# A change to a kernel

A Trainium2 kernel in Tile. Each change is traced through the code before it is run; then its result is given, and at the end why.

## The inputs

From the reference program:

~~~python
kernel_name = 'mk_pixart_seq_d2_seqx_r4_8dd993'
~~~

The reference program's inputs, by name, type and shape:

~~~text
x: float32 [16, 256, 256]
cond_1024: float32 [16, 256]
ctx_768: float32 [16, 256, 192]
L0_xcond_ln1_w: float32 [256]
L0_xcond_ln1_b: float32 [256]
L0_xcond_g1_w: float32 [256, 256]
L0_xcond_g1_b: float32 [256]
L0_xcond_b1_w: float32 [256, 256]
L0_xcond_b1_b: float32 [256]
L0_xcond_ln2_w: float32 [256]
L0_xcond_ln2_b: float32 [256]
L0_xcond_g2_w: float32 [256, 256]
L0_xcond_g2_b: float32 [256]
L0_xcond_b2_w: float32 [256, 256]
L0_xcond_b2_b: float32 [256]
L0_xcond_sa_wq: float32 [256, 1024]
L0_xcond_sa_wkv: float32 [256, 2048]
L0_xcond_sa_wo: float32 [1024, 256]
L0_xcond_sa_bo: float32 [256]
L0_xcond_ca_lnc_w: float32 [192]
L0_xcond_ca_lnc_b: float32 [192]
L0_xcond_ca_wq: float32 [256, 1024]
L0_xcond_ca_wkv: float32 [192, 2048]
L0_xcond_ca_wo: float32 [1024, 256]
L0_xcond_ca_bo: float32 [256]
L0_xcond_ff_w1: float32 [256, 1024]
L0_xcond_ff_b1: float32 [1024]
L0_xcond_ff_w2: float32 [1024, 256]
L0_xcond_ff_b2: float32 [256]
L1_xcond_ln1_w: float32 [256]
L1_xcond_ln1_b: float32 [256]
L1_xcond_ln2_w: float32 [256]
L1_xcond_ln2_b: float32 [256]
L1_xcond_ln3_w: float32 [256]
L1_xcond_ln3_b: float32 [256]
L1_xcond_Wqkv: float32 [256, 768]
L1_xcond_bqkv: float32 [768]
L1_xcond_Wos: float32 [256, 256]
L1_xcond_bos: float32 [256]
L1_xcond_Wq: float32 [256, 256]
L1_xcond_bq: float32 [256]
L1_xcond_Wk: float32 [192, 256]
L1_xcond_bk: float32 [256]
L1_xcond_Wv: float32 [192, 256]
L1_xcond_bv: float32 [256]
L1_xcond_Woc: float32 [256, 256]
L1_xcond_boc: float32 [256]
L1_xcond_W1: float32 [256, 1024]
L1_xcond_b1: float32 [1024]
L1_xcond_W2: float32 [1024, 256]
L1_xcond_b2: float32 [256]
L1_xcond_Wmod: float32 [256, 1536]
L1_xcond_bmod: float32 [1536]
~~~

## The kernel

This version passes the check below. Parts that the changes do not touch are left out, as marked.

~~~python
from contextlib import ExitStack
import numpy as np
import concourse.bass as bass
import concourse.tile as tile
from concourse import mybir
from concourse.masks import make_identity
from concourse._compat import with_exitstack
F32 = mybir.dt.float32
I32 = mybir.dt.int32
AF = mybir.ActivationFunctionType
ALU = mybir.AluOpType
AX = mybir.AxisListType
P = 128
N = 256
D = 256
DC = 192
CW = 96
H = 16
EPS = 1e-5
NT = N // P
KC = D // P
SUM_HIGH = 1e15
LEAD_S = 1
S_BANKS = 4
# ... lines 25 to 31 stand in the diff
]
@with_exitstack
def fast(ctx: ExitStack, tc: tile.TileContext, a: dict, out: bass.AP, flag):
    nc = tc.nc
    NB = a["x"].shape[0]
    assert NB >= 5
    const = ctx.enter_context(tc.tile_pool(name="const", bufs=1))
    resid = ctx.enter_context(tc.tile_pool(name="resid", bufs=1))
    wpool = ctx.enter_context(tc.tile_pool(name="wpool", bufs=2))
    work = ctx.enter_context(tc.tile_pool(name="work", bufs=2))
    stat = ctx.enter_context(tc.tile_pool(name="stat", bufs=4))
    psum = ctx.enter_context(tc.tile_pool(name="psum", bufs=2, space=bass.MemoryType.PSUM))
    def ps(shape, name):
        return psum.tile(shape, F32, tag="m", name=name, bufs=2)
    def product(out, lhsT, rhs, start, stop):
        for g in range(4):
            cut = slice(32 * g, 32 * g + 32)
            nc.tensor.matmul(out[cut], lhsT[:, cut], rhs, start=start, stop=stop)
# ... lines 50 to 54 left out
    nc.gpsimd.memset(ones, 1.0)
    pat = const.tile([P, 4, 32], F32, name="pat")
    mask = const.tile([P, 6], F32, name="mask")
    rope = const.tile([P, 3, N], F32, name="rope")
    dram = ctx.enter_context(tc.tile_pool(name="dram", bufs=1, space=bass.MemoryType.DRAM))
    sums_seen = dram.tile([4 * NB, 4, 4, N], F32, name="sums_seen")
    row_of, n_rows = {}, 0
# ... lines 62 to 68 stand in the diff
        return cols[0:w, r + c : r + c + 1]
    xs = []
    def load_x(b):
# ... lines 72 to 78 stand in the diff
    sig = work.tile([NB, D], F32, tag="inv", name="sig")
    nc.scalar.activation(sig, cond, AF.Sigmoid)
    silu = work.tile([NB, D], F32, tag="inv", name="silu")
    nc.vector.tensor_mul(silu, sig, cond)
    condT = const.tile([P, 2, KC, NB], F32, name="condT")
    pc = ps([P, 2, KC, NB], "p_cond")
    for s, src in enumerate((cond, silu)):
        for c in range(KC):
            nc.tensor.transpose(pc[:, s, c, :], src[:, c * P : (c + 1) * P], ident[:NB, :NB])
    nc.vector.tensor_copy(condT, pc)
    pr = ps([P, n_rows], "p_rows")
    nc.tensor.transpose(pr, rows, ident[:n_rows, :n_rows])
    nc.vector.tensor_copy(cols, pr)
    def load_modulation(shift_w, scale_w, name):
        w = wpool.tile([P, KC, 2, D], F32, tag="mod", name=f"mod_{name}", bufs=1)
        nc.sync.dma_start(out=w[:, :, 0, :], in_=shift_w.rearrange("(c p) m -> p c m", p=P))
        nc.sync.dma_start(out=w[:, :, 1, :], in_=scale_w.rearrange("(c p) m -> p c m", p=P))
        return w
# ... lines 97 to 103 stand in the diff
                    nc.tensor.matmul(
                        pm[:, s, m, :], w[:, k, s, m * P : (m + 1) * P], condT[:, which, k, :],
                        start=(k == 0), stop=(k == KC - 1),
                    )
        for m in range(KC):
            one = stat.tile([P, NB], F32, tag="one", name=f"one_{name}_{m}", bufs=2)
            nc.vector.tensor_scalar(one, pm[:, 1, m, :], scale_b(m), 1.0, ALU.add, ALU.add)
            nc.vector.tensor_scalar(factor[:, m, :], one, ln_w(m), None, ALU.mult)
            nc.vector.tensor_scalar(one, one, ln_b(m), None, ALU.mult)
            nc.vector.scalar_tensor_tensor(addend[:, m, :], pm[:, 0, m, :], shift_b(m), one, ALU.add, ALU.add)
# ... lines 114 to 121 left out
    def layer1_modulation(i):
        at = 2 * (i - 1) * D
        w = load_modulation(
            a["L1_xcond_Wmod"][:, at : at + D], a["L1_xcond_Wmod"][:, at + D : at + 2 * D], f"b{i}"
        )
        c = at // P
# ... lines 128 to 131 left out
        )
    def chunked(src, p=P):
        return src.rearrange("(c p) m -> p c m", p=p)
    def broadcast_row(src, tag, name):
        t = wpool.tile([P, D], F32, tag=tag, name=name)
        nc.sync.dma_start(out=t, in_=src.partition_broadcast(P))
        return t
# ... lines 139 to 155 stand in the diff
    def load_layer1_self():
        w = wtile([P, KC, 3 * D], "wkv", "wqkv_b")
        nc.sync.dma_start(out=w, in_=chunked(a["L1_xcond_Wqkv"]))
        wo = wtile([P, KC, D], "wo", "wo_b1")
        nc.sync.dma_start(out=wo, in_=chunked(a["L1_xcond_Wos"]))
        return {"wq": w[:, :, 0:D], "wk": w[:, :, D : 2 * D], "wv": w[:, :, 2 * D :], "wo": wo,
                "bo": broadcast_row(a["L1_xcond_bos"], "bo", "bo_b1"),
                "bv": broadcast_row(a["L1_xcond_bqkv"][2 * D : 3 * D], "bv", "bv_b1"),
                "bq": lambda c: column("L1_xcond_bqkv", c), "bk": lambda c: column("L1_xcond_bqkv", 2 + c)}
# ... lines 165 to 175 stand in the diff
    def load_ffn(w1n, w2n, b1n, b2n, key):
        w1 = wtile([P, KC, 4 * D], "wq", f"w1_{key}")
        w2 = wtile([P, 8, D], "wo", f"w2_{key}")
        nc.sync.dma_start(out=w1, in_=chunked(a[w1n]))
        nc.sync.dma_start(out=w2, in_=chunked(a[w2n]))
        return {"w1": w1, "w2": w2, "b1": b1n, "bo": broadcast_row(a[b2n], "bo", f"bo_{key}")}
    wide_v = []
    def zero_values():
        for i in range(2):
            wide_v.append(work.tile([P, NT, 8, 64], F32, tag="v", name=f"wide_v{i}"))
            nc.gpsimd.memset(wide_v[i], 1.0)
    def normalized(src, width, name):
        st = stat.tile([P, NT, 6], F32, tag="bn", name=f"bn_{name}")
        mv = stat.tile([P, NT, 2], F32, tag="mv", name=f"mv_{name}")
        for t in range(NT):
            nc.vector.bn_stats(st[:, t, :], src[:, t, :])
        for t in range(NT):
            nc.vector.bn_aggr(mv[:, t, :], st[:, t, :])
        ve = stat.tile([P, NT], F32, tag="ve", name=f"ve_{name}")
        nc.vector.tensor_scalar(ve, mv[:, :, 1], EPS, None, ALU.add)
        rstd = stat.tile([P, NT], F32, tag="rstd", name=f"rstd_{name}")
        nc.gpsimd.tensor_tensor(rstd, ve, neg_half, ALU.pow)
        xh = work.tile([P, NT, width], F32, tag="xh", name=f"xh_{name}", bufs=1)
        for t in range(NT):
            nc.vector.tensor_scalar(
                xh[:, t, :], src[:, t, :], mv[:, t, 0:1], rstd[:, t : t + 1], ALU.subtract, ALU.mult
            )
        return xh
    def turn(xh, nb, name):
        blocks = work.tile([P, nb, 2, NT, 32], F32, tag="blocks", name=f"blocks_{name}")
        for t in range(NT):
            nc.vector.transpose(
                blocks[:, :, :, t, :], xh[:, t, :].rearrange("p (c b j) -> p b c j", b=nb, j=32)
            )
        turned = dram.tile([32, nb * 2 * NT, 4, 32], F32, tag="turned", name=f"turned_{name}", bufs=4)
        for g in range(4):
            nc.sync.dma_start(
                out=turned[:, :, g, :],
                in_=blocks[32 * g : 32 * g + 32].rearrange("p b c t j -> p (b c t) j"),
# ... lines 215 to 225 stand in the diff
        dst = work.tile([cw, 2, N], F32, tag=tag, name=name)
        nc.scalar.activation(dst[:, 0, :], pt[:, 0, :], AF.Identity, bias=bias(0), scale=scale(0))
        eng.tensor_scalar(dst[:, 1, :], pt[:, 1, :], scale(1), bias(1), ALU.mult, ALU.add)
        return dst
    ctx_tiles = {}
    def load_ctx(job):
        b, key = job["b"], job["key"]
        if job["layer"] == 0:
            t = work.tile([P, NT, DC], F32, tag="ctx", name=f"ctx_{key}")
# ... lines 235 to 242 stand in the diff
    def add_bias(job):
        x = xs[job["b"]]
        for t in range(NT):
            nc.gpsimd.tensor_tensor(x[:, t, :], x[:, t, :], job["phase"]["w"]["bo"], ALU.add)
# ... lines 247 to 257 stand in the diff
        job["hT"] = hT = affine(
            job.pop("hraw"), P,
            lambda c: factor[:, c, b : b + 1], lambda c: addend[:, c, b : b + 1], "hT", f"hT_{key}",
            nc.vector if b == 0 and job["p"] == 0 else nc.gpsimd,
        )
        if not job["cross"]:
# ... lines 264 to 270 stand in the diff
    def prepare_values(job, part):
        if job["kind"] == "ffn":
            return
        w, key, kT = job["phase"]["w"], job["key"], job["kT"]
        if job["layer"] == 0:
# ... lines 276 to 287 stand in the diff
            job["v"] = wide_v[job["index"] % 2]
            pv = ps([P, NT, D], f"p_v_{key}")
            for t in range(NT):
                for k in range(2):
                    product(pv[:, t, :], kT[:, k, t * P : (t + 1) * P], w["wv"][:, k, :], k == 0, k == 1)
            for t in range(NT):
                nc.vector.tensor_tensor(
                    job["v"][:, t].rearrange("p q (r e) -> p q r e", e=16)[:, :, 0:4:3, :],
# ... lines 296 to 316 stand in the diff
            c = u // 2
            cut = slice(c * P, (c + 1) * P)
            pq = ps([P, 2, N], f"p_qk_{key}_{u}")
            for s, (wt, src) in enumerate(((w["wq"], job["hT"]), (w["wk"], job["kT"]))):
                for k in range(2):
                    product(pq[:, s, :], wt[:, k, cut], src[:, k, :], k == 0, k == 1)
            q = work.tile([P, N], F32, tag="q1", name=f"q_{key}_{u}")
            nc.scalar.activation(q, pq[:, 0, :], AF.Identity, bias=w["bq"](c))
            k1 = work.tile([P, 2, N], F32, tag="k1", name=f"k_{key}_{u}")
            nc.vector.scalar_tensor_tensor(
                k1, pq[:, 1:2, :].to_broadcast([P, 2, N]), w["bk"](c),
                mask[:, 0:2].rearrange("p (e o) -> p e o", o=1).to_broadcast([P, 2, N]), ALU.add, ALU.mult,
            )
            for e in range(2):
# ... lines 331 to 346 stand in the diff
                    )
        prs = []
        for p in range(2):
            pr = work.tile([P, 2, NT, N], F32, tag="pr", name=f"pr_{key}_{u}_{p}", bufs=4)
            nc.scalar.activation(pr, sc[p], AF.Exp, scale=0.125 if job["layer"] == 0 else 0.25)
            prs.append(pr)
        job["pr"][u] = prs
    def stage_t(job, u, p):
        pr = job["pr"][u][p]
        both = work.tile([P, 2, N], F32, tag="both", name=f"both_{job['key']}_{u}_{p}")
        nc.vector.tensor_tensor(both, pr[:, :, 0, :], pr[:, :, 1, :], ALU.add)
        job["both"].setdefault(u, []).extend(both[:, h, :] for h in range(2))
    def stage_o(job, u):
        key, v = job["key"], job["v"]
        prs = job["pr"].pop(u)
        first, last = u == 0, u == 3
        if first and job["layer"] == 0:
            job["sums"] = psum.tile([P, N], F32, tag="sums", name=f"p_sum_{key}", bufs=1)
        if job["layer"] == 0:
            o = psum.tile([P, 2, N], F32, tag="o", name=f"p_o_{key}_{u}", bufs=1)
            for half in range(2):
                for t in range(NT):
                    for h in range(4):
                        at = (4 * u + h) * 64 + 32 * half
                        nc.tensor.matmul(
                            o[32 * h : 32 * h + 32, half, :], v[:, t, at : at + 32], prs[h // 2][:, h % 2, t, :],
                            start=(t == 0), stop=(t == NT - 1),
                        )
        else:
            c, e = u // 2, u % 2
            if e == 0:
                job["po"] = psum.tile([P, 2, N], F32, tag=("o", "sums")[c], name=f"p_o_{key}_{u}", bufs=1)
# ... lines 379 to 385 left out
        if job["layer"] == 0:
            both = job["both"].pop(u)
            for h in range(4):
                nc.tensor.matmul(
                    job["sums"][32 * h : 32 * h + 32, :], pat[:, u, :], both[h], start=first, stop=last
                )
        if job["layer"] == 0:
            raw = work.tile([P, 2, N], F32, tag="part", name=f"raw_{key}_{u}", bufs=6)
            nc.scalar.copy(raw, o)
            job["raw"].append(raw)
        elif e == 1:
            if c == 0:
                job["parts"].append(work.tile([P, 2, N], F32, tag="part", name=f"oT_{key}", bufs=6))
            raw = job["parts"][0][:, c, :]
            nc.scalar.activation(raw, o[:, 0, :], AF.Copy, scale=mask[:, 0:1])
# ... lines 401 to 403 left out
            nc.vector.scalar_tensor_tensor(raw, o[:, 1, :], mask[:, 1:2], raw, ALU.mult, ALU.add)
            if c == 1:
                nc.vector.scalar_tensor_tensor(
                    job["sums"], o[:, 1, :], mask[:, 3:4], job["sums"], ALU.mult, ALU.add
                )
            nc.vector.scalar_tensor_tensor(
                job["sums"], o[:, 0, :], mask[:, 4 + c : 5 + c], job["sums"], ALU.mult, ALU.add
            )
        if last:
            sums = job.pop("sums")
            if job["layer"] == 0:
                r = work.tile([P, N], F32, tag="inv", name=f"inv_{key}")
                rows_of = [slice(32 * h, 32 * h + 4) for h in range(4)]
            else:
                r = sums
                rows_of = [slice(32 * h, 32 * h + 32, 8) for h in range(4)]
# ... lines 420 to 431 left out
    def normalize(job):
        if job["layer"] == 1:
            invert(job)
        key, r = job["key"], job.pop("inv")
        if job["layer"] == 0:
            for u in range(4):
                spread = work.tile([P, 1, N], F32, tag="spread", name=f"spread_{key}_{u}", bufs=3)
                nc.vector.stream_shuffle(spread[:, 0, :], r, [u] * 32)
                part = job["raw"][u]
                nc.gpsimd.tensor_tensor(part, part, spread.to_broadcast([P, 2, N]), ALU.mult)
                job["parts"].append(part)
        else:
            part = job["parts"][0]
            for c in range(2):
                spread = work.tile([P, 1, N], F32, tag="spread", name=f"spread_{key}_{c}", bufs=3)
                nc.vector.stream_shuffle(spread[:, 0, :], r, [16 + 8 * c] * 16 + [8 * c] * 16)
                nc.gpsimd.tensor_tensor(part[:, c, :], part[:, c, :], spread[:, 0, :], ALU.mult)
    def ffn_hidden(job, u):
        w, key = job["phase"]["w"], job["key"]
        ph = ps([P, 2, N], f"p_h_{key}_{u}")
        g = work.tile([P, 2, N], F32, tag="part", name=f"g_{key}_{u}", bufs=6)
        for c in range(2):
            for k in range(KC):
                nc.tensor.matmul(
                    ph[:, c, :], w["w1"][:, k, (2 * u + c) * P : (2 * u + c + 1) * P], job["hT"][:, k, :],
# ... lines 457 to 460 left out
        job["parts"].append(g)
    def finish(job, strips=False):
        b, key, w = job["b"], job["key"], job["phase"]["w"]
        wt = w["w2"] if job["kind"] == "ffn" else w["wo"]
        n = 2 * len(job["parts"])
        py = ps([P, NT, D], f"p_y_{key}")
        for t in range(NT):
            for c in range(n):
                (product if strips else nc.tensor.matmul)(
                    py[:, t, :], job["parts"][c // 2][:, c % 2, t * P : (t + 1) * P], wt[:, c, :],
                    start=(c == 0), stop=(c == n - 1),
                )
        nc.vector.tensor_tensor(xs[b], py, xs[b], ALU.add)
# ... lines 474 to 476 left out
    def look_outside():
        worst = const.tile([P, 2], F32, name="worst")
        every = wtile([P, 4 * NB * 16 * N // P], "wkv", "every")
        nc.sync.dma_start(out=every, in_=sums_seen.rearrange("(p n) h r q -> p (n h r q)", p=4 * NB)
                          .rearrange("p (s m) -> (p s) m", s=P // (4 * NB)))
        nc.vector.tensor_reduce(worst[:, 0:1], every, AX.X, ALU.add)
# ... lines 483 to 485 left out
    def count_outside():
        pw = ps([1, 2], "p_within")
        nc.tensor.matmul(pw, ones, within, start=True, stop=True)
        both = const.tile([1, 2], F32, name="both")
        nc.vector.tensor_copy(both, pw)
        total = const.tile([1, 1], F32, name="total")
        nc.vector.tensor_tensor(total, both[:, 0:1], both[:, 1:2], ALU.add)
        nc.vector.tensor_scalar(flag, total, -1.0, 2.0 * P, ALU.mult, ALU.add)
    phases = [
        {"layer": 0, "kind": "attn", "cross": False, "load": lambda: load_layer0_attention("sa"),
         "mod_load": lambda: layer0_modulation(1)},
        {"layer": 0, "kind": "attn", "cross": True, "load": lambda: load_layer0_attention("ca"), "mod_load": None},
        {"layer": 0, "kind": "ffn", "cross": False, "mod_load": lambda: layer0_modulation(2),
         "load": lambda: load_ffn("L0_xcond_ff_w1", "L0_xcond_ff_w2", "L0_xcond_ff_b1", "L0_xcond_ff_b2", "a")},
        {"layer": 1, "kind": "attn", "cross": False, "load": load_layer1_self, "mod_load": lambda: layer1_modulation(1)},
        {"layer": 1, "kind": "attn", "cross": True, "load": load_layer1_cross, "mod_load": lambda: layer1_modulation(2)},
        {"layer": 1, "kind": "ffn", "cross": False, "mod_load": lambda: layer1_modulation(3),
         "load": lambda: load_ffn("L1_xcond_W1", "L1_xcond_W2", "L1_xcond_b1", "L1_xcond_b2", "b")},
    ]
    def load_phase(p):
        ph = phases[p]
        ph["make_mod"] = ph["mod_load"]() if ph["mod_load"] else lambda: phases[p - 1]["mod"]
        ph["w"] = ph["load"]()
    jobs, units = [], []
# ... lines 510 to 516 stand in the diff
    def keys_ahead(i):
        rotary = i + 2 < len(units) and jobs[units[i + 2][0]]["layer"] == 0 and jobs[units[i + 2][0]]["kind"] == "attn"
        adds = i >= 0 and jobs[units[i][0]]["layer"] == 0 and jobs[units[i][0]]["kind"] == "attn"
        for s in range(2):
            if adds:
                stage_t(jobs[units[i][0]], units[i][1], s)
            if rotary:
                stage_rotary(jobs[units[i + 2][0]], units[i + 2][1], s)
        if i + 3 < len(units):
            j, u = units[i + 3]
            if jobs[j]["kind"] == "attn" and jobs[j]["layer"] == 1:
                stage_a(jobs[j], u)
    def scores_ahead(i):
        if i + 1 < len(units):
            j, u = units[i + 1]
            if jobs[j]["kind"] == "attn":
                stage_s(jobs[j], u)
    load_phase(0)
    for dst, name in ((rope, "rope"), (pat, "pat"), (mask, "mask")):
        nc.sync.dma_start(out=dst, in_=a[name])
    for b in range(1, NB):
# ... lines 538 to 541 left out
    with tc.manual_schedule(engines=engines):
        jobs[0]["hraw"] = ps([P, KC, N], "p_hT")
        xh = normalized(xs[0], D, "first")
        for c in range(KC):
            for t in range(NT):
                nc.tensor.transpose(
                    jobs[0]["hraw"][:, c, t * P : (t + 1) * P], xh[:, t, c * P : (c + 1) * P], ident
                )
        prepare_input(jobs[0])
        add_bias(jobs[0])
        for part in range(2):
            prepare_values(jobs[0], part)
# ... lines 554 to 556 left out
        for job in jobs[1:3]:
            prepare_norm(job)
        prepare_fetch(jobs[1])
        prepare_input(jobs[1])
        for i, (j, u) in enumerate(units):
            job = jobs[j]
            ffn, layer0 = job["kind"] == "ffn", job["layer"] == 0
            prev = jobs[j - 1] if j else None
            nxt = jobs[j + 1] if j + 1 < len(jobs) else None
            after = jobs[j + 2] if j + 2 < len(jobs) else None
            third = jobs[j + 3] if j + 3 < len(jobs) else None
# ... lines 568 to 572 left out
            for job_ahead, layer in ((third, 0), (after, 1)):
                if u == 0 and job_ahead is not None and job_ahead["cross"] and job_ahead["layer"] == layer:
# ... lines 575 to 598 left out
                if layer0 and u == 1 and prev is not None:
                    finish(prev, strips=True)
                if layer0 and u >= 2 and nxt is not None:
                    prepare_values(nxt, u - 2)
                if u == 0 and not layer0 and prev["kind"] == "attn":
                    normalize(prev)
            if u == 3 and after is not None:
# ... lines 606 to 611 stand in the diff
@with_exitstack
def general(ctx: ExitStack, tc: tile.TileContext, a: dict, out: bass.AP):
    nc = tc.nc
    NB = a["x"].shape[0]
    assert NB >= 2
    const = ctx.enter_context(tc.tile_pool(name="const", bufs=1))
    resid = ctx.enter_context(tc.tile_pool(name="resid", bufs=1))
    wpool = ctx.enter_context(tc.tile_pool(name="wpool", bufs=2))
    work = ctx.enter_context(tc.tile_pool(name="work", bufs=2))
    stat = ctx.enter_context(tc.tile_pool(name="stat", bufs=4))
    psum = ctx.enter_context(tc.tile_pool(name="psum", bufs=3, space=bass.MemoryType.PSUM))
    def ps(shape, name):
        return psum.tile(shape, F32, tag="m", name=name, bufs=6 - S_BANKS)
    flip = [0]
    def evacuate(dst, src):
        flip[0] ^= 1
        if flip[0]:
            nc.scalar.copy(dst, src)
        else:
            nc.vector.tensor_copy(dst, src)
# ... lines 632 to 640 left out
    row_of, n_rows = {}, 0
    for name, size, width in [
        ("L0_xcond_ln1_w", D, P), ("L0_xcond_ln1_b", D, P), ("L0_xcond_g1_b", D, P), ("L0_xcond_b1_b", D, P),
        ("L0_xcond_ln2_w", D, P), ("L0_xcond_ln2_b", D, P), ("L0_xcond_g2_b", D, P), ("L0_xcond_b2_b", D, P),
        ("L0_xcond_ff_b1", 4 * D, P), ("L0_xcond_ca_lnc_w", DC, CW), ("L0_xcond_ca_lnc_b", DC, CW),
        ("L1_xcond_ln1_w", D, P), ("L1_xcond_ln1_b", D, P), ("L1_xcond_ln2_w", D, P), ("L1_xcond_ln2_b", D, P),
        ("L1_xcond_ln3_w", D, P), ("L1_xcond_ln3_b", D, P), ("L1_xcond_bmod", 6 * D, P), ("L1_xcond_b1", 4 * D, P),
    ]:
        row_of[name] = (n_rows, size // width, width)
        n_rows += size // width
    head_rows = {"q1": n_rows, "k1": n_rows + 4, "q2": n_rows + 8, "k2": n_rows + 12}
    n_rows += 16
    rows = const.tile([n_rows, P], F32, name="rows")
    nc.gpsimd.memset(rows, 0.0)
    cols = const.tile([P, n_rows], F32, name="cols")
    def load_rows():
        for name, (r, n, w) in row_of.items():
            nc.sync.dma_start(out=rows[r : r + n, 0:w], in_=a[name].rearrange("(r w) -> r w", w=w))
        for key, src in (
            ("q1", a["L1_xcond_bqkv"][0:D]), ("k1", a["L1_xcond_bqkv"][D : 2 * D]),
            ("q2", a["L1_xcond_bq"]), ("k2", a["L1_xcond_bk"]),
        ):
            r = head_rows[key]
            nc.sync.dma_start(
                out=rows[r : r + 4, :].rearrange("r (j e) -> r j e", e=32)[:, :, 0:16],
                in_=src.rearrange("(r j e) -> r j e", r=4, e=16),
            )
    def column(name, c):
        r, _, w = row_of[name]
        return cols[0:w, r + c : r + c + 1]
    cond = const.tile([NB, D], F32, name="cond")
    nc.sync.dma_start(out=cond, in_=a["cond_1024"])
    load_rows()
    rope = const.tile([P, 2, 2, N], F32, name="rope")
    sig = const.tile([NB, D], F32, name="sig")
    nc.scalar.activation(sig, cond, AF.Sigmoid)
    silu = const.tile([NB, D], F32, name="silu")
    nc.vector.tensor_mul(silu, sig, cond)
    condT = const.tile([P, 2, KC, NB], F32, name="condT")
    pc = ps([P, 2, KC, NB], "p_cond")
    for s, src in enumerate((cond, silu)):
        for c in range(KC):
            nc.tensor.transpose(pc[:, s, c, :], src[:, c * P : (c + 1) * P], ident[:NB, :NB])
    nc.vector.tensor_copy(condT, pc)
    pr = ps([P, n_rows], "p_rows")
# ... lines 686 to 692 left out
    def modulation(name, which, w, ln_w, ln_b, shift_b, scale_b):
        factor = const.tile([P, KC, NB], F32, name=f"fac_{name}")
        addend = const.tile([P, KC, NB], F32, name=f"add_{name}")
        pm = ps([P, 2, KC, NB], f"p_mod_{name}")
# ... lines 697 to 717 left out
    def layer1_modulation(i):
        at = 2 * (i - 1) * D
# ... lines 720 to 733 left out
    def chunked(src, p=P):
        return src.rearrange("(c p) m -> p c m", p=p)
# ... lines 736 to 739 left out
    def wtile(shape, tag, name):
        return wpool.tile(shape, F32, tag=tag, name=name)
    def load_layer0_attention(kind):
        pre = f"L0_xcond_{kind}_"
        kp = P if kind == "sa" else CW
        wq = wtile([P, KC, H * 64], "wq", f"wq_{kind}")
        wkv = wtile([kp, 2, 2 * H * 64], "wkv", f"wkv_{kind}")
        wo = wtile([P, 8, D], "wo", f"wo_{kind}")
        for half in range(2):
            cut = slice(half * 512, (half + 1) * 512)
            nc.sync.dma_start(out=wq[:, :, cut], in_=chunked(a[pre + "wq"])[:, :, cut])
            nc.sync.dma_start(out=wkv[:, :, cut], in_=chunked(a[pre + "wkv"], kp)[:, :, cut])
            cut = slice(1024 + half * 512, 1024 + (half + 1) * 512)
# ... lines 753 to 763 left out
    def load_layer1_self():
        raw = wtile([P, KC, 3 * D], "wkv", "wqkv_b")
        nc.sync.dma_start(out=raw, in_=chunked(a["L1_xcond_Wqkv"]))
        wide = wtile([P, 2, KC, H * 32], "wq", "wide_b1")
        spread(wide[:, 0], raw[:, :, 0:D])
        spread(wide[:, 1], raw[:, :, D : 2 * D])
        wo = wtile([P, KC, D], "wo", "wo_b1")
# ... lines 771 to 774 left out
    def load_layer1_cross():
        raw = wtile([P, 3, 2, D], "wkv", "wqkv_c")
# ... lines 777 to 779 left out
        wide = wtile([P, 2, 2, H * 32], "wq", "wide_b2")
        spread(wide[:, 0], raw[:, 0])
        spread(wide[0:CW, 1], raw[0:CW, 1])
        wo = wtile([P, KC, D], "wo", "wo_b2")
# ... lines 784 to 788 left out
        w1 = wtile([P, KC, 4 * D], "wq", f"w1_{key}")
        w2 = wtile([P, 8, D], "wo", f"w2_{key}")
# ... lines 791 to 793 left out
    def normalized(src, width, name):
        st = stat.tile([P, NT, 6], F32, tag="bn", name=f"bn_{name}")
        mv = stat.tile([P, NT, 2], F32, tag="mv", name=f"mv_{name}")
        for t in range(NT):
            nc.vector.bn_stats(st[:, t, :], src[:, t, :])
        for t in range(NT):
            nc.vector.bn_aggr(mv[:, t, :], st[:, t, :])
        ve = stat.tile([P, NT], F32, tag="ve", name=f"ve_{name}")
        nc.vector.tensor_scalar(ve, mv[:, :, 1], EPS, None, ALU.add)
        rstd = stat.tile([P, NT], F32, tag="rstd", name=f"rstd_{name}")
        nc.gpsimd.tensor_tensor(rstd, ve, neg_half, ALU.pow)
        xh = work.tile([P, NT, width], F32, tag="xh", name=f"xh_{name}")
        for t in range(NT):
            nc.vector.tensor_scalar(
                xh[:, t, :], src[:, t, :], mv[:, t, 0:1], rstd[:, t : t + 1], ALU.subtract, ALU.mult
            )
        return xh
# ... lines 811 to 823 left out
    ctx_tiles = {}
# ... lines 825 to 827 left out
        ctx_tiles[job["key"]] = t
    def prepare(job):
        b, key, w = job["b"], job["key"], job["phase"]["w"]
        factor, addend = job["phase"]["mod"]
        xh = normalized(xs[b], D, key)
# ... lines 833 to 840 left out
        kT, kp = hT, P
        if job["cross"]:
            kp = CW
            src = ctx_tiles.pop(key)
            if job["layer"] == 0:
                pt = transposed(normalized(src, DC, f"c{key}"), CW, f"cT_{key}")
                kT = affine(
# ... lines 848 to 850 left out
            else:
                kT = work.tile([CW, 2, N], F32, tag="cT", name=f"cT_{key}")
# ... lines 853 to 855 left out
        if job["layer"] == 0:
            for half in range(2):
                v = work.tile([P, NT, 512], F32, tag="v", name=f"v_{key}_{half}", bufs=3)
                for t in range(NT):
                    pv = ps([P, 512], f"p_v_{key}_{half}_{t}")
# ... lines 861 to 867 left out
        else:
            v = work.tile([P, NT, D], F32, tag="v", name=f"v_{key}", bufs=3)
            pv = ps([P, NT, D], f"p_v_{key}")
# ... lines 871 to 879 left out
    def project(job, chunk):
        w, key = job["phase"]["w"], job["key"]
        pq = ps([P, 2, N], f"p_qk_{key}_{chunk}")
        for s, (wt, src) in enumerate(((w["wq"], job["hT"]), (w["wk"], job["kT"]))):
# ... lines 884 to 889 left out
    def stage_a(job, u):
        key = job["key"]
        if job["layer"] == 0:
            pq = project(job, u)
# ... lines 894 to 897 left out
            turned = work.tile([P, 2, N], F32, tag="turned", name=f"turned_{key}_{u}")
            nc.gpsimd.tensor_tensor(turned, plain, rope[:, 0], ALU.mult)
            qk = work.tile([P, 2, N], F32, tag="qk", name=f"qk_{key}_{u}", bufs=4)
# ... lines 901 to 903 left out
        elif u % 2 == 0:
            chunk = u // 2
            qb, kb = (head_rows[n] + chunk for n in job["phase"]["w"]["bias"])
            pq = project(job, chunk)
            qk = work.tile([P, 2, N], F32, tag="qk", name=f"qk_{key}_{u}", bufs=4)
# ... lines 909 to 912 left out
    def stage_s(job, u):
        key = job["key"]
        qk, at, hd = job["qk"].pop(u)
        step = 64 if job["layer"] == 0 else 32
        pr = work.tile([P, 2, NT, N], F32, tag="pr", name=f"pr_{key}_{u}", bufs=3)
# ... lines 918 to 936 left out
    def stage_t(job, u):
        key = job["key"]
        pr, inv = job["soft"].pop(u)
# ... lines 940 to 951 left out
    def stage_o(job, u):
        key = job["key"]
# ... lines 954 to 958 left out
        for j in range(2):
            at = ((2 * u + j) % per) * hd
# ... lines 961 to 966 left out
        units = 4 if job["layer"] == 0 else 8
        if u % units == 0:
            job["o"].append(work.tile([P, NT, 2 * units * hd], F32, tag="o", name=f"o_{key}_{u}", bufs=3))
# ... lines 970 to 975 left out
        b, key = job["b"], job["key"]
        py = ps([P, NT, D], f"p_y_{key}")
# ... lines 978 to 984 left out
    def finish_attention(job):
        key = job["key"]
        n = 8 if job["layer"] == 0 else 2
        parts = []
        for i in range(n // 2):
            src = job["o"][i // 2][:, :, (i % 2) * 2 * P : (i % 2 + 1) * 2 * P]
# ... lines 991 to 995 left out
        w, key = job["phase"]["w"], job["key"]
# ... lines 997 to 1014 left out
    phases = [
# ... lines 1016 to 1021 left out
        {"layer": 1, "kind": "attn", "cross": True, "load": load_layer1_cross, "mod_load": lambda: layer1_modulation(2)},
        {"layer": 1, "kind": "ffn", "cross": False, "mod_load": lambda: layer1_modulation(3),
# ... lines 1024 to 1030 left out
    jobs, units = [], []
    for p, ph in enumerate(phases):
        for b in range(NB):
            job = {"phase": ph, "p": p, "layer": ph["layer"], "kind": ph["kind"], "cross": ph["cross"], "b": b,
                   "key": f"{p}_{b}", "qk": {}, "soft": {}, "prT": {}, "o": [], "parts": [], "last": p == len(phases) - 1}
            n = 8 if ph["kind"] == "attn" else 4
            units += [(len(jobs), u, n) for u in range(n)]
            jobs.append(job)
    def ahead(i, stage):
        if i < len(units):
            j, u, _ = units[i]
            if jobs[j]["kind"] == "attn":
                stage(jobs[j], u)
    load_x(0)
    load_phase(0)
    nc.sync.dma_start(out=rope, in_=a["rope"])
    for b in range(1, NB):
        load_x(b)
    for j in range(2):
        if j < len(jobs) and jobs[j]["cross"]:
            load_ctx(jobs[j])
    prepare(jobs[0])
# ... lines 1053 to 1057 left out
    for i, (j, u, n) in enumerate(units):
        job = jobs[j]
        if u == 0 and job["b"] == 0 and job["p"] + 1 < len(phases):
            load_phase(job["p"] + 1)
        if u == (4 if job["kind"] == "attn" else 1):
            if j + 2 < len(jobs) and jobs[j + 2]["cross"]:
                load_ctx(jobs[j + 2])
            if j + 1 < len(jobs):
                prepare(jobs[j + 1])
# ... lines 1067 to 1079 left out
def rope_tables():
    d = np.arange(P) % 64
    inv = 1.0 / np.float32(10000.0) ** (2 * (d // 2) / 64).astype(np.float32)
    ang = (inv.astype(np.float32)[:, None] * np.arange(N, dtype=np.float32)[None, :]).astype(np.float64)
    sign = np.where(d % 2 == 0, -1.0, 1.0)[:, None]
    cos, sin = np.cos(ang), sign * np.sin(ang)
    return np.stack([np.stack([cos * 0.125, cos], 1), np.stack([sin * 0.125, sin], 1)], 1).astype(np.float32)
def tables():
    i = np.arange(P) % 32
    inv = 1.0 / np.float32(10000.0) ** (2 * i / 64).astype(np.float32)
    ang = (inv.astype(np.float32)[:, None] * np.arange(N, dtype=np.float32)[None, :]).astype(np.float64)
    rope = np.stack([np.cos(ang), np.sin(ang), -np.sin(ang)], 1).astype(np.float32)
    pat = np.zeros((P, 4, 32), np.float32)
    for u in range(4):
# ... lines 1094 to 1100 stand in the diff
    return np.concatenate(out).astype(np.float32)
def split_pairs(w):
    return w.reshape(-1, 4, 4, 32, 2).transpose(0, 1, 4, 2, 3).reshape(-1, H * 64)
def split_halves(w):
    return w.reshape(4, 4, 2, 32, D).transpose(0, 2, 1, 3, 4).reshape(H * 64, D)
def kernel(**inputs):
# ... lines 1107 to 1118 stand in the diff
        v = np.ascontiguousarray(value)
        arrays[f"in_{name}"] = v
        aps[name] = nc.dram_tensor(f"in_{name}", v.shape, mybir.dt.from_np(v.dtype), kind="ExternalInput").ap()
    out = nc.dram_tensor("out_0", inputs["x"].shape, F32, kind="ExternalOutput").ap()
    with tile.TileContext(nc) as tc:
        with tc.tile_pool(name="verdict", bufs=1) as verdict:
            flag = verdict.tile([1, 1], I32, name="flag")
            fast(tc, aps, out, flag)
            outside = nc.values_load(flag[0:1, 0:1])
            with tc.If(outside > 0):
                general(tc, {**aps, "rope": aps["rope_pairs"]}, out)
    return run(nc, [arrays], core_ids=[0]).results[0]["out_0"]
~~~

## The check

Each version is built for the chip and then run in the instruction-level simulator with its race detector on. The run must end, and the outputs must be finite and agree with the reference within bounds. A version can fail by a data race, a semaphore race, a deadlock, NaN or inf, wrong values, a read of memory that it has not written, or a refusal by the build. The simulator fills memory that was never written with NaN and refuses most reads of bytes that still belong to an earlier tile. Tile gives a tile its slot at its first write; tiles of one tag take their slots in the order in which the code first writes them, while other ready work may be reordered; a deadlock over slots is found when the kernel is built.

## Change 1, to the kernel above

~~~diff
--- before.py
+++ after.py
@@ -25,7 +25,7 @@
 VECTORS = [
     ("L0_xcond_ln1_w", D, P), ("L0_xcond_ln1_b", D, P), ("L0_xcond_g1_b", D, P), ("L0_xcond_b1_b", D, P),
     ("L0_xcond_ln2_w", D, P), ("L0_xcond_ln2_b", D, P), ("L0_xcond_g2_b", D, P), ("L0_xcond_b2_b", D, P),
-    ("L0_xcond_ff_b1", 4 * D, P), ("L0_xcond_ca_lnc_w", DC, CW), ("L0_xcond_ca_lnc_b", DC, CW),
+    ("L0_xcond_ff_b1", 4 * D, P), ("L0_xcond_ca_lnc_w", D, P), ("L0_xcond_ca_lnc_b", D, P),
     ("L1_xcond_ln1_w", D, P), ("L1_xcond_ln1_b", D, P), ("L1_xcond_ln2_w", D, P), ("L1_xcond_ln2_b", D, P),
     ("L1_xcond_ln3_w", D, P), ("L1_xcond_ln3_b", D, P), ("L1_xcond_bmod", 6 * D, P), ("L1_xcond_b1", 4 * D, P),
     ("L1_xcond_bqkv", 2 * D, P), ("L1_xcond_bq", D, P), ("L1_xcond_bk", D, P),
@@ -62,7 +62,7 @@
     for name, size, width in VECTORS:
         row_of[name] = (n_rows, size // width, width)
         n_rows += size // width
-    rows = work.tile([n_rows, P], F32, tag="m1", name="rows")
+    rows = work.tile([n_rows, P], F32, tag="m0", name="rows")
     cols = const.tile([P, n_rows], F32, name="cols")
     def column(name, c):
         r, _, w = row_of[name]
@@ -72,7 +72,7 @@
         t = resid.tile([P, NT, D], F32, tag=f"x{b}", name=f"x{b}")
         nc.sync.dma_start(out=t, in_=a["x"][b].rearrange("(t p) d -> p t d", p=P))
         xs.append(t)
-    cond = work.tile([NB, D], F32, tag="m2", name="cond")
+    cond = work.tile([NB, D], F32, tag="m1", name="cond")
     nc.sync.dma_start(out=cond, in_=a["cond_1024"])
     load_x(0)
     nc.sync.dma_start(out=rows, in_=a["rows"])
@@ -97,7 +97,7 @@
     def modulation(name, which, w, ln_w, ln_b, shift_b, scale_b):
         factor = const.tile([P, KC, NB], F32, name=f"fac_{name}")
         addend = const.tile([P, KC, NB], F32, name=f"add_{name}")
-        pm = ps([P, 2, KC, NB], f"p_mod_{name}")
+        pm = psum.tile([P, 2, KC, NB], F32, tag="o", name=f"p_mod_{name}", bufs=1)
         for s in range(2):
             for m in range(KC):
                 for k in range(KC):
@@ -139,17 +139,16 @@
     def wtile(shape, tag, name):
         return wpool.tile(shape, F32, tag=tag, name=name)
     def load_layer0_attention(kind):
-        kp = P if kind == "sa" else CW
         wq = wtile([P, KC, H * 64], "wq", f"wq_{kind}")
-        wkv = wtile([kp, 2, 2 * H * 64], "wkv", f"wkv_{kind}")
+        wkv = wtile([P, 2, 2 * H * 64], "wkv", f"wkv_{kind}")
         wo = wtile([P, 8, D], "wo", f"wo_{kind}")
         for part in range(2):
             cut = slice(1024 + part * 512, 1024 + (part + 1) * 512)
-            nc.sync.dma_start(out=wkv[:, :, cut], in_=chunked(a[f"{kind}_wkv"], kp)[:, :, cut])
+            nc.sync.dma_start(out=wkv[:, :, cut], in_=chunked(a[f"{kind}_wkv"])[:, :, cut])
         for part in range(2):
             cut = slice(part * 512, (part + 1) * 512)
             nc.sync.dma_start(out=wq[:, :, cut], in_=chunked(a[f"{kind}_wq"])[:, :, cut])
-            nc.sync.dma_start(out=wkv[:, :, cut], in_=chunked(a[f"{kind}_wkv"], kp)[:, :, cut])
+            nc.sync.dma_start(out=wkv[:, :, cut], in_=chunked(a[f"{kind}_wkv"])[:, :, cut])
         nc.sync.dma_start(out=wo, in_=chunked(a[f"{kind}_wo"]))
         return {"wq": wq, "wk": wkv, "wv": wkv[:, :, H * 64 :], "wo": wo,
                 "bo": broadcast_row(a[f"L0_xcond_{kind}_bo"], "bo", f"bo_{kind}")}
@@ -165,11 +164,11 @@
     def load_layer1_cross():
         w = wtile([P, 3, 2, D], "wkv", "wqkv_c")
         nc.sync.dma_start(out=w[:, 0], in_=chunked(a["L1_xcond_Wq"]))
-        nc.sync.dma_start(out=w[0:CW, 1], in_=chunked(a["L1_xcond_Wk"], CW))
-        nc.sync.dma_start(out=w[0:CW, 2], in_=chunked(a["L1_xcond_Wv"], CW))
+        nc.sync.dma_start(out=w[:, 1], in_=chunked(a["Wk_filled"]))
+        nc.sync.dma_start(out=w[:, 2], in_=chunked(a["Wv_filled"]))
         wo = wtile([P, KC, D], "wo", "wo_b2")
         nc.sync.dma_start(out=wo, in_=chunked(a["L1_xcond_Woc"]))
-        return {"wq": w[:, 0], "wk": w[0:CW, 1], "wv": w[0:CW, 2], "wo": wo,
+        return {"wq": w[:, 0], "wk": w[:, 1], "wv": w[:, 2], "wo": wo,
                 "bo": broadcast_row(a["L1_xcond_boc"], "bo", "bo_b2"),
                 "bv": broadcast_row(a["L1_xcond_bv"], "bv", "bv_b2"),
                 "bq": lambda c: column("L1_xcond_bq", c), "bk": lambda c: column("L1_xcond_bk", c)}
@@ -215,11 +214,31 @@
             )
         return turned
     def fetched(turned, nb, name):
-        raw = work.tile([nb * 32, 2, N], F32, tag="fetched", name=f"fetched_{name}")
+        raw = work.tile([P, 2, N], F32, tag="fetched", name=f"fetched_{name}")
         for g in range(nb):
             nc.sync.dma_start(
                 out=raw[32 * g : 32 * g + 32].rearrange("p c n -> p (c n)"),
                 in_=turned[:, 4 * g : 4 * g + 4].rearrange("i m a j -> i (m a j)"),
+            )
+        return raw
+    def turn_context(xh, name):
+        blocks = work.tile([P, 6, NT, 32], F32, tag="blocks", name=f"blocks_{name}")
+        for t in range(NT):
+            nc.vector.transpose(blocks[:, :, t, :], xh[:, t, :].rearrange("p (m j) -> p m j", j=32))
+        turned = dram.tile([32, 6, NT, 4, 32], F32, tag="turned_context", name=f"turned_{name}", bufs=4)
+        for g in range(4):
+            nc.sync.dma_start(
+                out=turned[:, :, :, g, :].rearrange("i m t j -> i (m t) j"),
+                in_=blocks[32 * g : 32 * g + 32].rearrange("p m t j -> p (m t) j"),
+            )
+        return turned
+    def fetched_context(turned, name):
+        raw = work.tile([P, 2, N], F32, tag="fetched", name=f"fetched_{name}")
+        for g in range(4):
+            tail = 4 + g % 2
+            nc.sync.dma_start(
+                out=raw[32 * g : 32 * g + 32],
+                in_=turned[:, g : tail + 1 : tail - g].rearrange("i m t a j -> i m (t a j)"),
             )
         return raw
     def affine(pt, cw, scale, bias, tag, name, eng=nc.gpsimd):
@@ -235,8 +254,8 @@
             nc.sync.dma_start(out=t, in_=a["ctx_768"][b].rearrange("(t p) d -> p t d", p=P))
             ctx_tiles[key] = t
         else:
-            job["kT"] = work.tile([CW, 2, N], F32, tag="cT", name=f"cT_{key}")
-            nc.sync.dma_start(out=job["kT"], in_=a["ctx_turned"][b].rearrange("(c p) n -> p c n", p=CW))
+            job["kT"] = work.tile([P, 2, N], F32, tag="cT", name=f"cT_{key}")
+            nc.sync.dma_start(out=job["kT"], in_=a["ctx_turned"][b].rearrange("(c p) n -> p c n", p=P))
     def prepare_norm(job):
         job["turned"] = turn(normalized(xs[job["b"]], D, job["key"]), 4, job["key"])
         add_bias(job)
@@ -247,11 +266,11 @@
     def prepare_context(job):
         if job["cross"] and job["layer"] == 0:
             key = job["key"]
-            job["cturned"] = turn(normalized(ctx_tiles.pop(key), DC, f"c{key}"), 3, f"c{key}")
+            job["cturned"] = turn_context(normalized(ctx_tiles.pop(key), DC, f"c{key}"), f"c{key}")
     def prepare_fetch(job):
         job["hraw"] = fetched(job.pop("turned"), 4, job["key"])
         if "cturned" in job:
-            job["craw"] = fetched(job.pop("cturned"), 3, f"c{job['key']}")
+            job["craw"] = fetched_context(job.pop("cturned"), f"c{job['key']}")
     def prepare_input(job):
         b, key = job["b"], job["key"]
         factor, addend = job["phase"]["mod"]
@@ -264,7 +283,7 @@
             job["kT"] = hT
         elif job["layer"] == 0:
             job["kT"] = affine(
-                job.pop("craw"), CW,
+                job.pop("craw"), P,
                 lambda c: column("L0_xcond_ca_lnc_w", c), lambda c: column("L0_xcond_ca_lnc_b", c),
                 "cT", f"cT_{key}",
             )
@@ -276,12 +295,21 @@
             if part == 0:
                 job["v"] = work.tile([P, NT, H * 64], F32, tag="v", name=f"v_{key}")
             t = part
-            for half in range(2):
-                cut = slice(half * 512, (half + 1) * 512)
-                pv = ps([P, 512], f"p_v_{key}_{half}_{t}")
-                for k in range(2):
+            cuts = [slice(half * 512, (half + 1) * 512) for half in range(2)]
+            pvs = [ps([P, 512], f"p_v_{key}_{half}_{t}") for half in range(2)]
+            for half, (pv, cut) in enumerate(zip(pvs, cuts)):
+                for k in range(1 if job["cross"] else 2):
                     product(pv, kT[:, k, t * P : (t + 1) * P], w["wv"][:, k, cut], k == 0, k == 1)
-                nc.scalar.copy(job["v"][:, t, cut], pv)
+                if not job["cross"]:
+                    nc.scalar.copy(job["v"][:, t, cut], pv)
+            if job["cross"]:
+                for half, (pv, cut) in enumerate(zip(pvs, cuts)):
+                    r = slice(64 * half, 64 * half + 64)
+                    nc.tensor.matmul(
+                        pv, kT[r, 1, t * P : (t + 1) * P], w["wv"][r, 1, cut], start=False, stop=True
+                    )
+                for pv, cut in zip(pvs, cuts):
+                    nc.scalar.copy(job["v"][:, t, cut], pv)
         elif part == 0:
             if not wide_v:
                 zero_values()
@@ -296,21 +324,41 @@
                     pv[:, t, :].rearrange("p (q r e) -> p q r e", r=2, e=16),
                     w["bv"].rearrange("p (q r e) -> p q r e", r=2, e=16), ALU.add,
                 )
-    def stage_rotary(job, u, s):
-        w, key = job["phase"]["w"], job["key"]
-        wt, src = ((w["wq"], job["hT"]), (w["wk"], job["kT"]))[s]
-        pq = ps([P, 2, N], f"p_qk_{key}_{u}_{s}")
+    def start_keys(job, u):
+        key = job["key"]
+        tiles = job["pq"][u] = [ps([P, 2, N], f"p_qk_{key}_{u}_{half}") for half in range(2)]
         for half in range(2):
             at = (2 * u + half) * P
-            for k in range(2):
-                product(pq[:, half, :], wt[:, k, at : at + P], src[:, k, :], k == 0, k == 1)
-        m1 = work.tile([P, 2, N], F32, tag="m1", name=f"m1_{key}_{u}_{s}")
-        nc.vector.tensor_tensor(m1, pq, rope[:, 0:1, :].to_broadcast([P, 2, N]), ALU.mult)
-        m2 = work.tile([P, 2, N], F32, tag="m2", name=f"m2_{key}_{u}_{s}")
-        nc.vector.tensor_tensor(m2[:, ::-1, :], pq, rope[:, 1:3, :], ALU.mult)
-        r = work.tile([P, 2, N], F32, tag="qk", name=f"qk_{key}_{u}_{s}", bufs=4)
-        nc.gpsimd.tensor_tensor(r, m1, m2, ALU.add)
-        job["qk"].setdefault(u, []).append(r)
+            r = slice(64 * half, 64 * half + 64)
+            nc.tensor.matmul(
+                tiles[half][:, 1, :], job["phase"]["w"]["wk"][r, 1, at : at + P], job["kT"][r, 1, :],
+                start=True, stop=False,
+            )
+    def stage_rotary(job, u, half):
+        w, key, cross = job["phase"]["w"], job["key"], job["cross"]
+        at = (2 * u + half) * P
+        pq = job["pq"][u][half] if cross else ps([P, 2, N], f"p_qk_{key}_{u}_{half}")
+        for k in range(1 if cross else 2):
+            product(
+                pq[:, 1, :], w["wk"][:, k, at : at + P], job["kT"][:, k, :],
+                k == 0 and not cross, k == 1 or cross,
+            )
+        for k in range(2):
+            product(pq[:, 0, :], w["wq"][:, k, at : at + P], job["hT"][:, k, :], k == 0, k == 1)
+        turns = []
+        for s in range(2):
+            m = work.tile([P, 2, N], F32, tag=f"m{s}", name=f"m{s}_{key}_{u}_{half}")
+            which = s if half == 0 else 2 * s
+            nc.vector.tensor_tensor(m, pq, rope[:, which : which + 1, :].to_broadcast([P, 2, N]), ALU.mult)
+            turns.append(m)
+        job["turns"].append(turns)
+        if half == 1:
+            (even_cos, even_sin), (odd_cos, odd_sin) = job["turns"]
+            job["turns"] = []
+            for out, (x, y) in enumerate(((even_cos, odd_sin), (odd_cos, even_sin))):
+                r = work.tile([P, 2, N], F32, tag="qk", name=f"qk_{key}_{u}_{out}", bufs=4)
+                nc.gpsimd.tensor_tensor(r, x, y, ALU.add)
+                job["qk"].setdefault(u, []).append(r)
     def stage_a(job, u):
         w, key = job["phase"]["w"], job["key"]
         if u % 2 == 0:
@@ -331,16 +379,16 @@
                 job["qk"][u + e] = (q, k1[:, e, :])
     def stage_s(job, u):
         key = job["key"]
-        q, k = job["qk"].pop(u)
+        pair = job["qk"].pop(u)
         sc = [psum.tile([P, 2, NT, N], F32, tag="s", name=f"p_s_{key}_{u}_{p}", bufs=2) for p in range(2)]
         for t in range(NT):
             for half in range(2 if job["layer"] == 0 else 1):
                 for h in range(4):
                     r = slice(32 * h, 32 * h + 32)
                     if job["layer"] == 0:
-                        lhs, rhs = k[r, half, t * P : (t + 1) * P], q[r, half, :]
+                        lhs, rhs = pair[half][r, 1, t * P : (t + 1) * P], pair[half][r, 0, :]
                     else:
-                        lhs, rhs = k[r, t * P : (t + 1) * P], q[r, :]
+                        lhs, rhs = pair[1][r, t * P : (t + 1) * P], pair[0][r, :]
                     nc.tensor.matmul(
                         sc[h // 2][:, h % 2, t, :], lhs, rhs,
                         start=(half == 0), stop=(half == 1 or job["layer"] == 1),
@@ -510,7 +558,7 @@
     for p, ph in enumerate(phases):
         for b in range(NB):
             job = {"phase": ph, "p": p, "layer": ph["layer"], "kind": ph["kind"], "cross": ph["cross"], "b": b,
-                   "key": f"{p}_{b}", "index": len(jobs), "qk": {}, "pr": {}, "both": {}, "raw": [], "parts": [],
+                   "key": f"{p}_{b}", "index": len(jobs), "qk": {}, "pr": {}, "both": {}, "pq": {}, "turns": [], "raw": [], "parts": [],
                    "last": p == len(phases) - 1}
             units += [(len(jobs), u) for u in range(4)]
             jobs.append(job)
@@ -606,6 +654,10 @@
                 prepare_input(after)
             if ffn or layer0:
                 scores_ahead(i)
+            if i + 3 < len(units):
+                jk, uk = units[i + 3]
+                if jobs[jk]["layer"] == 0 and jobs[jk]["cross"]:
+                    start_keys(jobs[jk], uk)
             if job["last"] and u == 0 and job["b"] in (1, 4):
                 (look_outside if job["b"] == 1 else count_outside)()
         finish(jobs[-1])
@@ -1094,7 +1146,10 @@
         pat[:, u, u::4] = 1.0
     mask = np.stack([i < 16, i >= 16] + [i // 8 == k for k in range(4)], 1).astype(np.float32)
     return {"rope": rope, "pat": pat, "mask": mask}
+def last_twice(v, axis=0):
+    return np.concatenate([v, np.take(v, np.arange(128, DC), axis)], axis)
 def vector_rows(inputs):
+    inputs = {**inputs, **{n: last_twice(inputs[n]) for n in ("L0_xcond_ca_lnc_w", "L0_xcond_ca_lnc_b")}}
     out = []
     for name, size, width in VECTORS:
         out.append(np.pad(inputs[name][:size].reshape(-1, width), ((0, 0), (0, P - width))))
@@ -1107,12 +1162,15 @@
     import concourse.bacc as bacc
     from concourse.bass_utils import run_bass_kernel_spmd as run
     inputs = {k: np.asarray(v) for k, v in inputs.items()}
-    laid = {"rope_pairs": rope_tables(), **tables(), "ctx_turned": inputs["ctx_768"].transpose(0, 2, 1), "rows": vector_rows(inputs)}
+    laid = {"rope_pairs": rope_tables(), **tables(), "ctx_turned": last_twice(inputs["ctx_768"].transpose(0, 2, 1), 1), "rows": vector_rows(inputs)}
     for kind in ("sa", "ca"):
         wkv = inputs[f"L0_xcond_{kind}_wkv"]
         laid[f"{kind}_wq"] = split_pairs(inputs[f"L0_xcond_{kind}_wq"])
         laid[f"{kind}_wkv"] = np.concatenate([split_pairs(wkv[:, : H * 64]), wkv[:, H * 64 :]], 1)
         laid[f"{kind}_wo"] = split_halves(inputs[f"L0_xcond_{kind}_wo"])
+    laid["ca_wkv"] = last_twice(laid["ca_wkv"])
+    for n in "kv":
+        laid[f"W{n}_filled"] = np.pad(inputs[f"L1_xcond_W{n}"], ((0, D - DC), (0, 0)))
     nc = bacc.Bacc("TRN2", target_bir_lowering=False, num_devices=1)
     arrays, aps = {}, {}
     for name, value in {**inputs, **laid}.items():
~~~

### Trace

1. Hunks in order.
- `VECTORS`: the context norm rows become `D, P`, 2 rows each.
- `rows` moves to tag `m0` and `cond` to tag `m1`.
- `pm` moves from PSUM tag `m` to tag `o`, bufs=1.
- `wkv` is `[P, 2, 2048]` for both kinds. The layer-1 cross weights come from `Wk_filled` and `Wv_filled` on all 128 partitions.
- `fetched` is always P wide. `turn_context` and `fetched_context` are new, with DRAM tag `turned_context`.
- Layer-1 `kT` is `[P, 2, N]`, and `affine` for the context uses P.
- `prepare_values` holds two `m` banks, and its cross tail is a K=64 matmul per half.
- `start_keys` is new, `stage_rotary` is split by half, with tags `m0`/`m1` and four products.
- `stage_s` reads `pair`, the job gains `pq` and `turns`, and the loop end calls `start_keys`.
- Host: `last_twice`, the padded weights and the new rows.

2. Host data. `last_twice` on 192 entries gives 192 + 64 = 256: chunk 0 is channels 0..127, chunk 1 is 128..191 twice. `vector_rows` takes `[:256]` and reshapes to (2,128), so the row count stays 2+2, and `column(...,1)` holds 128..191 on both partition halves. It works on a copied dict, so `general` still receives the 192-long inputs. `ctx_turned` is doubled on axis 1, giving (NB,256,256). `ca_wkv` becomes (256,2048), and `chunked` yields `[128,2,2048]`. Shapes agree.

3. Layer-1 cross. Does the doubled context count channels twice? `Wk_filled` pads rows 192..255 with zero, so chunk 1 partitions 64..127 multiply duplicates by 0. All of those bytes are written by the DMA, so no NaN enters. The sum is the 192-channel sum.

4. Context turn. `blocks[32a+i, m, t, j] = xh[32a+j, t, 32m+i]`. The write for a=g puts it at `turned[i,m,t,a,j]`; m stride 256 and t stride 128 merge into `(m t)`. The fetch slices: g=0 gives 0:5:4 = {0,4}; g=1 gives 1:6:4 = {1,5}; g=2 gives 2:5:2 = {2,4}; g=3 gives 3:6:2 = {3,5}. Partition 32g+i therefore gets channel 32g+i in column 0 and 128+32(g%2)+i in column 1. That is the doubled layout, and the free index t·128+a·32+j is the token. All 128 partitions of `raw` are written. The DRAM read after write goes through a pool tile that Tile tracks.

5. Key accumulation bits. A `pq` tile is 2·256·4 = 2048 bytes, one bank. `start_keys` writes columns 256..511 with `start=True` on all four quadrants, clearing the bank's bits and then setting those columns. In `stage_rotary` the cross product has `k == 0 and not cross` = False, so it adds. Only afterwards does the query product use `start=True` on columns 0..255. The Trainium skill's PSUM page states that `first_mm` clears bits over the whole bank and not data; the key sum is complete by then, so nothing is lost. In the non-cross path keys k=0,1 finish before the queries as well.

6. Row tiles. Half 0 uses partitions 0..63 and half 1 uses 64..127. Do they share a bank? They write `tiles[0]` and `tiles[1]`, two slots of tag `m`, hence two banks. In `prepare_values` the halves write `pvs[0]` and `pvs[1]`, again separate. Both operands of each matmul start at the same partition. The K=128 products before and after cover every row group, so they are not in one tiling mode with the K=64 matmuls here, and such a pair in one bank keeps program order on TensorE. Channel count: 128 + 64 = 192 for each half.

7. Value bits. `product(pv..., k == 0, ...)` starts each `[P,512]` bank; the tail has `start=False` and adds on all 128 partitions. No other start falls in that bank between the two. The ScalarE copies follow the tail.

8. Rotary algebra. Half 0: `which = s` gives cos, sin. Half 1: `which = 2*s` gives cos, -sin. Output 0 is even·cos − odd·sin; output 1 is odd·cos + even·sin. Index 0 of each is the query and index 1 the key, and `stage_s` reads `pair[half][r, 1, ...]` as stationary and `[r, 0, :]` as moving. Layer 1 stores `(q, k1)` and reads `pair[1]`, `pair[0]`. Each `tensor_tensor` has one PSUM input, and GpSimd reads only SBUF.

9. SBUF slots. `m0` has two tiles per unit, one per half, bufs=2; the next unit's first write waits on the GpSimd adds already issued. `qk` at `keys_ahead(i)`: unit i+1 holds 2 and unit i+2 takes 2, so 4 of 4; unit i+1 is consumed by `stage_s` in iteration i before i+3 needs slots. `rows` and `cond` have their last readers in the setup code.

10. PSUM `m` slots: can held key tiles deadlock? `start_keys(units[i+3])` at the end of trip i fills both; `keys_ahead(i+1)` handles `units[(i+1)+2]`, the same unit. For NB=5, the first trip is i=17, unit 20, then `keys_ahead(18)`; a middle one is i=25, unit 28, then `keys_ahead(26)`; the last is i=36, unit 39, then `keys_ahead(37)`. Any `m` request between would wait for ever. Printed `m` users within a layer-0 attention trip are `finish(prev)` at u==1 and `prepare_values` at u>=2. The tail after them is printed and contains no `keys_ahead`, so that call sits in the earlier omitted lines, before them. `ffn_hidden` and `stage_a` belong to other phases. The remaining user was modulation, now in `o`.

11. PSUM `o` slot. In layer 0 each `o` is released by `nc.scalar.copy(raw, o)` in the same `stage_o`. In layer 1 `po` of c=0 is opened at u=0 and closed at u=1; a modulation issued between those would wait on later TensorE work. The line that calls `make_mod` is left out, so its trip is not visible. At a u==0 start, or at u 2 or 3, `o` is free. This stays an open risk, without evidence of failure. Totals: s 4 banks, m 2, o 1, sums 1, so 8.

12. Is `kT` there for `start_keys`? At u==1 of job j the target is job j+1, whose `prepare_input` ran at u==3 of job j-1. `cT` has two slots, and the one reused at u==3 of job j was last read by its keys at u==1.

13. Names. `out` inside `stage_rotary` is a local loop variable. `pq` and `turns` exist in every fast job.

14. Forecast. Layout, bits, banks and algebra all close on printed lines. The riskiest access is the key partial held in both `m` banks across a trip boundary, closed by the i+3 / (i+1)+2 match and the move of `pm` to `o`. The leftover risk is a slot deadlock at the unseen modulation call. The expected result is a pass.

Verdict before the run: it passes the check (chance of passing: 82 in 100).

### Result

The version passed the check. It also gave the right result on a Trainium2 chip.

## Why change 1 passed

A near version deadlocked:

~~~text
DeadlockException: Deadlock detected!
Tile p_mod_a2_10375 (needed by I-10376, InstMatmult from kernel.py::104) is waiting for a slot of tag 'm' of pool 'psum' (bufs=2); all of that tag's slots are held by p_qk_1_3_0_0_10369, p_qk_1_3_0_1_10370.
If the tiles on a line above must be live at the same time, raise bufs= for their tag or give some of them another tag.
  line 1181, in kernel: with tile.TileContext(nc) as tc:
~~~

From that version to this one:

~~~diff
--- before.py
+++ after.py
@@ -98,5 +98,5 @@
         factor = const.tile([P, KC, NB], F32, name=f"fac_{name}")
         addend = const.tile([P, KC, NB], F32, name=f"add_{name}")
-        pm = ps([P, 2, KC, NB], f"p_mod_{name}")
+        pm = psum.tile([P, 2, KC, NB], F32, tag="o", name=f"p_mod_{name}", bufs=1)
         for s in range(2):
             for m in range(KC):
@@ -339,6 +339,4 @@
         at = (2 * u + half) * P
         pq = job["pq"][u][half] if cross else ps([P, 2, N], f"p_qk_{key}_{u}_{half}")
-        for k in range(2):
-            product(pq[:, 0, :], w["wq"][:, k, at : at + P], job["hT"][:, k, :], k == 0, k == 1)
         for k in range(1 if cross else 2):
             product(
@@ -346,4 +344,6 @@
                 k == 0 and not cross, k == 1 or cross,
             )
+        for k in range(2):
+            product(pq[:, 0, :], w["wq"][:, k, at : at + P], job["hT"][:, k, :], k == 0, k == 1)
         turns = []
         for s in range(2):
~~~

The easiest place to break is slot tag `m`, which has two PSUM slots. At the end of a trip `start_keys(jobs[jk], uk)` writes two `m` tiles for `units[i + 3]`. They are read only in the next trip, when `keys_ahead` reaches `units[i + 2]`, the same unit. Any new `m` tile asked for in between needs a slot whose release lies behind it.

The near version did that. Its `pm = ps([P, 2, KC, NB], ...)` made `p_mod_a2` wait while `p_qk_1_3_0_0` and `p_qk_1_3_0_1` held both slots. The message names all three tiles. Here `pm` has tag `o`, bufs=1, whose layer-0 tile is released by `nc.scalar.copy(raw, o)`.

The near version's other difference was hidden by the deadlock and is not run. There the query product with `start=True` came between the key partial and the rest of the key sum. The Trainium skill's PSUM page says `first_mm` clears the bits of the whole bank for the quadrants written, so the later key product would overwrite the partial. Here the key sum ends first, and cleared bits leave its data intact.

The trace in hindsight. The forecast was right. Step 10 decided it: units 20, 28 and 39 match between i+3 and (i+1)+2, and modulation is named as the remaining `m` user. Step 5 closes the second risk, the order of key and query in one bank.

Step 1 is false in a count: `stage_rotary` "with four products" holds for self-attention only. A cross half issues one key product and two query products, three in all.

Steps 10 and 11 rested on left-out lines for where `keys_ahead` and `make_mod` are called. The pass settles that modulation in `o` finds a slot and that no other tile blocks the held `m` pair. The message also shows that a modulation did fall in that window.

To carry over. When a change holds PSUM tiles of one tag across a loop-trip boundary, list every other request for that tag before their release. When a partial sum stays open in a bank, check that no `start=True` matmul hits that bank and quadrant before the sum is complete.
